# A change to a kernel

A Trainium2 kernel in raw Bass. Each change is traced through the code before it is run; then its result is given, and at the end why.

## The inputs

The reference program's inputs, by name, type and shape:

~~~text
x: float32 [16, 128, 256]
ctx_1024: float32 [16, 128, 256]
mask_BxS2_ff1: float32 [16, 128]
L0_xattn_Wq: float32 [256, 256]
L0_xattn_bq: float32 [256]
L0_xattn_Wk: float32 [256, 256]
L0_xattn_bk: float32 [256]
L0_xattn_Wv: float32 [256, 256]
L0_xattn_bv: float32 [256]
L0_xattn_Wo: float32 [256, 256]
L0_xattn_bo: float32 [256]
L0_ffn_Wr: float32 [256, 8]
L0_ffn_rb: float32 [8]
L0_ffn_W1: float32 [8, 256, 512]
L0_ffn_W2: float32 [8, 512, 256]
L0_ffn_W3: float32 [8, 256, 512]
L0_ffn_Ws1: float32 [256, 512]
L0_ffn_Ws2: float32 [512, 256]
L0_ffn_Ws3: float32 [256, 512]
L1_xattn_Wq: float32 [256, 256]
L1_xattn_bq: float32 [256]
L1_xattn_Wk: float32 [256, 256]
L1_xattn_bk: float32 [256]
L1_xattn_Wv: float32 [256, 256]
L1_xattn_bv: float32 [256]
L1_xattn_Wo: float32 [256, 256]
L1_xattn_bo: float32 [256]
L1_ffn_router_weight: float32 [16, 256]
L1_ffn_e_bias: float32 [16]
L1_ffn_gate_w: float32 [16, 128, 256]
L1_ffn_up_w: float32 [16, 128, 256]
L1_ffn_down_w: float32 [16, 256, 128]
L1_ffn_sh_gate_w: float32 [256, 256]
L1_ffn_sh_up_w: float32 [256, 256]
L1_ffn_sh_down_w: float32 [256, 256]
~~~

## The kernel

This version passes the check below. Parts that the changes do not touch are left out, as marked.

~~~python
from contextlib import ExitStack
import numpy as np
import concourse.bass as bass
from concourse import mybir
B, S, D = 16, 128, 256
HEADS, HD = 16, 16
P = 128
KT = D // P
BLK = 4
NBLK = B // BLK
TOK = B * S
N = BLK * S
GRP = 4
NG = HEADS // GRP
VW = 32
E0, E1 = 8, 16
TOP0, TOP1 = 2, 4
UNITS = 18
EPS = 1e-5
LOGIT_SCALE = 1.0 / 16.0
ROUTE_SCALE = 2.5
TILE = 256
TILES = (TOK * TOP0 + E0 * (TILE - 1)) // TILE
XW = D + 2
SHARED = UNITS - 2
BIG = 3.3895313892515355e38
def program(nc, x, ctxT, maskrow, tab_in, ident_in, aw, ab, arow, rw, rrow, fw, sort_in, empty_in, sorted_x, summed, out):
# ... lines 28 to 33 left out
    with ctx:
        def sb(stack, name, shape, dt):
            return stack.enter_context(nc.sbuf_tensor(name, shape, dt))
        def sem(name):
            return ctx.enter_context(nc.semaphore(name))
        xres = sb(ctx, "xres", [P, B, D], F32)
        xT_hi = sb(ctx, "xT_hi", [P, KT, TOK], F32R)
        xT_lo = sb(ctx, "xT_lo", [P, KT, TOK], F32R)
        ident = sb(ctx, "ident", [P, P], F32)
        stats = sb(ctx, "stats", [P, 2, BLK, 6], F32)
        meanvar = sb(ctx, "meanvar", [P, NBLK, BLK, 2], F32)
        std = sb(ctx, "std", [P, NBLK, BLK], F32)
        rstd = sb(ctx, "rstd", [P, NBLK, BLK], F32)
        shift = sb(ctx, "shift", [P, NBLK, BLK], F32)
        eps_col = sb(ctx, "eps_col", [P, 1], F32)
# ... lines 49 to 60 left out
        bo_row = [sb(ctx, f"bo_row{l}", [P, D], F32) for l in range(2)]
        NE, TOPS = [E0, E1], [TOP0, TOP1]
# ... lines 63 to 74 left out
        at = ExitStack()
# ... lines 76 to 79 left out
        aw_lo = sb(at, "aw_lo", [P, 4, KT, D], F32R)
        k_full = sb(at, "k_full", [P, 2, KT, N], F32)
        rope_b = sb(at, "rope_b", [P, 2, N], F32)
        qk = sb(at, "qk", [P, 2, N], F32)
        q_half = sb(at, "q_half", [P, 2, KT, 2, N], F32)
        v_full = sb(at, "v_full", [P, 2, BLK, HEADS, VW], F32)
        prob = sb(at, "prob", [P, 2, NG, N], F32)
# ... lines 87 to 100 stand in the diff
        w_raw = sb(ft, "w_raw", [P, 4, 1536], F32)
        w_hi = [sb(ft, f"w_hi{i}", [P, 1536], F32R) for i in range(2)]
        y_sb = sb(ft, "y_sb", [P, 2, 2, D], F32)
# ... lines 104 to 110 left out
        act_sb = sb(ft, "act_sb", [P, 2, N], F32)
        hid = sb(ft, "hid", [P, 2, N], F32)
        xn_all = sb(ft, "xn_all", [P, B, XW], F32)
# ... lines 114 to 134 left out
        bank = [ctx.enter_context(nc.psum_tensor(f"bank{i}", [P, 512], F32)) for i in range(8)]
        s_in = sem("s_in")
        s_ident = sem("s_ident")
        s_first = sem("s_first")
        s_x = [sem(f"s_x{n}") for n in range(NBLK)]
        s_store = sem("s_store")
        s_set = sem("s_set")
        s_vset = sem("s_vset")
        s_cols = sem("s_cols")
        s_picks = sem("s_picks")
        s_wsplit = [sem(f"s_route_split{l}") for l in range(2)]
        def stage_sems(names, l):
            return {n: sem(f"{n}_{l}") for n in names}
        LN = {n: sem(n) for n in ("ln_stat", "ln_var", "ln_std", "ln_rstd", "ln_xn", "ln_T", "ln_hi", "ln_lo")}
# ... lines 149 to 153 left out
        FF = [stage_sems(["w_in0", "w_in1", "w_hi", "w_lo", "up", "act", "hid", "hhi", "hlo", "y", "acc",
                          "route"], l) for l in range(2)]
        RT = {n: sem(n) for n in ("rprod", "rT", "rturn", "rcopy", "rfun_in", "rfun")}
        TS = stage_sems(["const_in", "const", "pick", "rank", "idx", "scatter", "tlabel", "w_in0", "w_in1",
                         "w_in2", "w_in3", "w_hi", "w_lo",
# ... lines 159 to 187 stand in the diff
        STEPS = 2 * NBLK
# ... lines 189 to 192 left out
        def unit_bank(l, m, item):
            if m == 0 and l == 0:
# ... lines 195 to 219 stand in the diff
                sp.dma_start(bo_row[0][:], arow[0][1:2, :].to_broadcast([P, D])).then_inc(s_in, 16)
                sp.dma_start(bias_col[1][:], ab[1]).then_inc(s_in, 16)
                sp.dma_start(bv_row[1][:], arow[1][0:1, :].to_broadcast([P, D])).then_inc(s_in, 16)
                sp.dma_start(bo_row[1][:], arow[1][1:2, :].to_broadcast([P, D])).then_inc(s_in, 16)
# ... lines 224 to 226 left out
            for l in range(2):
                a, f, J = AT[l], FF[l], JT[l]
                if l > 0:
                    sp.wait_ge(TS["w_lo"], 2 * TILES - 2)
                    sp.dma_start(ctx_raw[:], ctxT[:, :, 0:N]).then_inc(a["ctx_in"], 16)
                    sp.wait_ge(TS["ycopy"], TILES)
                for i, w in enumerate(W_ORDER[l]):
                    if l == 0 and i < 2:
                        continue
# ... lines 236 to 247 stand in the diff
                    sp.wait_ge(a["ctx_lo"], n + 1)
                    sp.dma_start(ctx_raw[:], ctxT[:, :, n * N + N:n * N + 2 * N]).then_inc(a["ctx_in"], 16)
                if l == 0:
                    sp.dma_start(empty_row[:], empty_in).then_inc(TS["const_in"], 16)
                    sp.wait_ge(TS["const_in"], 16)
                    for c in range(2):
                        dst = sorted_x.rearrange("(t c p) d -> c p t d", c=2, p=P)[c]
                        src = empty_row[:, c, :].unsqueeze(1).to_broadcast([P, TILES, XW])
                        sp.dma_start(dst, src).then_inc(TS["const_in"], 16)
# ... lines 257 to 266 stand in the diff
                        if isinstance(it, int) and it == 0:
# ... lines 268 to 270 left out
                        rows = sorted_x[ds(j * TILE, TILE), :] if not isinstance(it, int) else \
# ... lines 272 to 279 left out
                    if TILES % 2:
                        tile_x(PAIRS, 0)
                    continue
                with sp.Fori(1, HALF) as it:
                    for par in range(2):
# ... lines 285 to 301 stand in the diff
                nc.gpsimd.tensor_tensor(w_hi[par][:, 0:W], raw, zero_col[:].to_broadcast([P, W]),
                                        ALU.subtract).then_inc(f["w_hi"], 1)
                pool.wait_ge(f["w_hi"], it * 2 + par + 1)
                nc.gpsimd.tensor_tensor(w_lo[par][:, 0:W], w_raw[:, par, 0:W],
                                        w_hi[par][:, 0:W].bitcast(F32), ALU.subtract).then_inc(f["w_lo"], 1)
# ... lines 307 to 365 left out
            def split_routers():
              for l in range(2):
                nc.gpsimd.tensor_copy(route_wr[l][:, :, 0, :], route_w[l][:]).then_inc(s_wsplit[l], 1)
                pool.wait_ge(s_wsplit[l], 1)
                nc.gpsimd.tensor_tensor(route_wr[l][:, :, 1, :], route_w[l][:],
                                        route_wr[l][:, :, 0, :].bitcast(F32), ALU.subtract).then_inc(s_wsplit[l], 1)
            for l in range(2):
# ... lines 373 to 389 left out
                if l == 0:
# ... lines 391 to 411 stand in the diff
                with pool.Fori(1, HALF) as it:
                    for par in range(2):
                        pool.wait_ge(f["y"], (it * 2 + par - 1) * (2 * NBLK))
# ... lines 415 to 449 stand in the diff
                    act.wait_ge(FF[0]["y"], STEPS * 2)
                elif not (isinstance(it, int) and it == 0):
                    act.wait_ge(TS["down"], it * 4 + s - 3)
                nc.scalar.activation(w_hi4[s][:], w_raw4[s], ACT.Copy).then_inc(TS["w_hi"], 1)
# ... lines 454 to 501 left out
            for l in range(2):
                a, f, J = AT[l], FF[l], JT[l]
                def weights_high(steps):
                    for i in steps:
                        act.wait_ge(a[f"aw_in{i % 2}"], 16 * (i // 2 + 1))
                        nc.scalar.activation(aw_hi[:, W_ORDER[l][i]].rearrange("p k d -> p (k d)"), aw_raw[:, i % 2, :],
                                             ACT.Copy).then_inc(a["aw_hi"], 1)
# ... lines 509 to 547 left out
                def attend():
                    context_high(1)
                    low_copy(0)
                    for b in range(B + 2):
# ... lines 552 to 561 left out
                        if b + 1 < B:
# ... lines 563 to 580 stand in the diff
                    weights_high(range(KV_WEIGHTS))
# ... lines 582 to 593 stand in the diff
                nc.scalar.activation(logit[:, :, 0:E], prods[:, :, 0, :], ACT.Copy,
                                     scale=LOGIT_SCALE if l == 0 else 1.0).then_inc(RT["rcopy"], 1)
                def router_function():
                    act.wait_ge(RT["rfun_in"], l + 1)
# ... lines 598 to 604 left out
                if l == 0:
# ... lines 606 to 618 left out
                    tile_out(*divmod(TILES - 1, 2))
# ... lines 620 to 622 left out
                with act.Fori(1, HALF) as it:
# ... lines 624 to 658 stand in the diff
                done = [0]
# ... lines 660 to 749 left out
            def sort_tokens(V, link, picked):
                E = E0
# ... lines 752 to 798 left out
            def tiles_back(n):
                dve.wait_ge(s_x[n], 32)
                rows = xres[:, BLK * n:BLK * (n + 1), :]
                nc.vector.tensor_tensor(rows, xn_all[:, BLK * n:BLK * (n + 1), 0:D], rows, ALU.add).then_inc(TS["add"], 1)
                dve.wait_ge(TS["add"], n + 1)
# ... lines 804 to 833 left out
            def first_constants():
                dve.wait_ge(s_in, 16 * 10)
                nc.vector.tensor_scalar(mask_b[:], mask_f, 1.0, -BIG, ALU.not_equal, ALU.mult).then_inc(s_vset, 1)
                nc.vector.tensor_scalar(mask_col[:], mask_col[:], 1.0, -BIG, ALU.not_equal, ALU.mult).then_inc(s_vset, 1)
                nc.vector.tensor_scalar(q_bias[:], quarter_col[:], bias_col[1][:, 3:4], None, ALU.mult).then_inc(s_vset, 1)
# ... lines 839 to 848 left out
            def pick_rows():
                nc.vector.tensor_copy(pick[:], pick_col[:].unsqueeze(2).to_broadcast([P, GRP, P])).then_inc(s_picks, 1)
            for l in range(2):
                a, f, J = AT[l], FF[l], JT[l]
                def weights_low(steps):
                    for i in steps:
                        w = W_ORDER[l][i]
                        dve.wait_ge(a["aw_hi"], i + 1)
                        nc.vector.tensor_tensor(aw_lo[:, w].rearrange("p k d -> p (k d)"), aw_raw[:, i % 2, :],
                                                aw_hi[:, w].rearrange("p k d -> p (k d)").bitcast(F32),
                                                ALU.subtract).then_inc(a["aw_lo"], 1)
# ... lines 860 to 885 left out
                def values(m, item):
                    h = (V0, V1).index(item)
                    if m == 0:
                        dve.wait_ge(a["vset"], 2)
                    dve.wait_ge(a["vps"], 2 * m + h + 1)
                    src = bank[unit_bank(l, m, item)]
                    for c in range(2):
                        nc.vector.tensor_tensor(v_full[:, m % 2, 2 * h + c, :, 0:HD],
                                                src[:, D * c:D * (c + 1)].rearrange("p (h d) -> p h d", h=HEADS),
                                                bv_row[l][:].rearrange("p (h d) -> p h d", h=HEADS),
                                                ALU.add).then_inc(a["v"], 1)
# ... lines 897 to 917 left out
                def output_low(b):
                    dve.wait_ge(a["ohi"], b + 1)
                    nc.vector.tensor_tensor(oT_lo[:, b % 2].rearrange("p k t -> p (k t)"), bank[7][:, 0:KT * P],
                                            oT_hi[:, b % 2].rearrange("p k t -> p (k t)").bitcast(F32),
                                            ALU.subtract).then_inc(a["olo"], 1)
                def residual(b):
# ... lines 924 to 929 stand in the diff
                        if b >= 2:
                            output_low(b - 2)
# ... lines 932 to 937 stand in the diff
                            made_item(made[0], made[1])
                        if b >= 2:
# ... lines 940 to 973 stand in the diff
                def between(ls, j):
# ... lines 975 to 999 left out
                for ls in range(STEPS - 2, STEPS):
# ... lines 1001 to 1019 stand in the diff
                                        (left[0](k), right[1](k)))]
                for i, (lh, rh) in enumerate(pairs):
                    last = nc.tensor.matmul(dst, lh, rh, start=(i == 0), stop=(i == len(pairs) - 1))
                return last
# ... lines 1024 to 1118 left out
            for l in range(2):
                a, f, J = AT[l], FF[l], JT[l]
                def unit(m, item):
                    u = unit_no(m, item)
                    w, r = (K_W, Q_W)[item in (Q0, Q1)], u % 2
                    def wt(part):
                        return lambda k: part[:, w, k, P * r:P * (r + 1)]
                    if item in (K0, K1):
# ... lines 1127 to 1132 stand in the diff
                def values(m, item):
                    pe.wait_ge(a["ctx_lo"], m + 1)
                    h = (V0, V1).index(item)
                    for c in range(2):
                        rows = slice(P * (2 * h + c), P * (2 * h + c + 1))
                        last = products(bank[unit_bank(l, m, item)][:, D * c:D * (c + 1)],
                                        (lambda k: ctx_hi[:, k, rows], lambda k: ctx_lo[:, k, rows]),
# ... lines 1140 to 1146 stand in the diff
                def scores(b):
                    n, c = divmod(b, BLK)
# ... lines 1149 to 1172 left out
                def scores_turned(b):
                    n, c = divmod(b, BLK)
                    if b >= 1:
                        pe.wait_ge(a["exp"], NG * b)
                    if b >= 2:
                        pe.wait_ge(a["olo"], b - 1)
                    if b >= 3:
                        pe.wait_ge(a["xadd"], b - 2)
# ... lines 1181 to 1186 stand in the diff
                            rows = slice(32 * r, 32 * r + 32)
                            nc.tensor.matmul(bank[4 + r][:, 256 * u:256 * u + 256], k_full[rows, n % 2, u, cols],
                                             q_half[rows, n % 2, u, :, cols], start=(u == 0), stop=False)
                    pe.wait_ge(a["lowcopy"], b + 1)
                    for h in range(GRP):
                        for r in range(NG):
                            rows = slice(32 * r, 32 * r + 32)
                            last = nc.tensor.matmul(bank[4 + r][:, S * h:S * (h + 1)], pick[rows, h, :],
# ... lines 1195 to 1201 stand in the diff
                    elif item in (K0, K1):
                        pe.wait_ge(a["kk"], 2 * m + unit_no(m, item) % 2 + 1)
                    else:
                        pe.wait_ge(a[f"q{unit_no(m, item) % 2}set"], 2 * m + 2)
# ... lines 1206 to 1251 left out
                def attend():
                    scores(0)
                    lows_turned(0)
                    for b in range(B + 2):
# ... lines 1256 to 1261 left out
                            weighed(b - 1)
# ... lines 1263 to 1268 stand in the diff
                            turned_back(b - 1)
                        if b >= 2:
                            projected(b - 2)
# ... lines 1272 to 1310 stand in the diff
                    for i, (p, k) in enumerate(pairs):
                        last = nc.tensor.matmul(bank[4 + n % 2][0:2 * E, :], route_wr[l][:, k].rearrange("p c e -> p (c e)"),
                                                p, start=(i == 0), stop=(i == len(pairs) - 1))
                    last.then_inc(RT["rprod"], 1)
                def router_turn(n):
                    pe.wait_ge(RT["rT"], NBLK * l + n + 1)
                    for t in range(BLK):
                        at_col = 2 * E * (BLK * n + t)
# ... lines 1319 to 1333 stand in the diff
                    experts(l, f, J, 0, True, True)
                    pe.wait_ge(f["acc"], STEPS * BLK)
# ... lines 1336 to 1354 left out
def kernel(**inputs):
# ... lines 1356 to 1382 left out
        cols = [b["k"], b["q"], b["k"][partner], b["q"][partner]]
# ... lines 1384 to 1386 left out
    rows = [np.arange(E0) * TILE, (np.arange(E0)[None, :] < np.arange(E0)[:, None]).reshape(-1), np.arange(TILES)]
# ... lines 1388 to 1396 left out
    def unit(linear, gated, out):
        return np.concatenate([flat(linear), flat(gated), flat(out)], axis=1)
# ... lines 1399 to 1413 left out
    sorted_x = nc.dram_tensor("sorted_x", (TILES * TILE, XW), _mybir.dt.float32, kind="Internal").ap()
    summed = nc.dram_tensor("summed", (1 + TOK + TILE, D), _mybir.dt.float32, kind="Internal").ap()
# ... lines 1416 to 1420 left out
~~~

## The check

Each version is built for the chip and then run in the instruction-level simulator with its race detector on. The run must end, and the outputs must be finite and agree with the reference within bounds. A version can fail by a data race, a semaphore race, a deadlock, NaN or inf, wrong values, a read of memory that it has not written, or a refusal by the build. The simulator fills memory that was never written with NaN and refuses most reads of bytes that still belong to an earlier tile. The race detector takes semaphore waits and drains, with what follows from them, as order. Queue order serves between TensorE's matmuls and transposes, except in the row-tile case below; on another engine it does not order a compute instruction's write after an earlier compute instruction's read, whatever the distance. It also counts as data races, when nothing orders them, two engines on one PSUM bank and 32-partition quadrant, reads included; two matmuls from different row tiles of one tiling mode into one bank and quadrant; and two Pool instructions in which different Q7 cores both read or both write the same 16 partitions, the cores being counted from each operand's start partition. A wait on an engine's compute instruction covers its earlier compute instructions. Most reads of SBUF or PSUM bytes last written under another tensor's name are refused, padding included.

## Change 1, to the kernel above

~~~diff
--- before.py
+++ after.py
@@ -87,14 +87,14 @@
         low_col = sb(at, "low_col", [P, 2, P], F32)
         low_row = sb(at, "low_row", [P, 2, P], F32)
         pick = sb(at, "pick", [P, GRP, P], F32)
+        at_gap = sb(at, "at_gap", [P, 4136], F32)
         rden = sb(at, "rden", [P, 2, HEADS], F32)
-        at_gap = sb(at, "at_gap", [P, 1600], F32)
         o_turned = sb(at, "o_turned", [P, 2, N], F32)
         o_sb = sb(at, "o_sb", [P, 2, HEADS, HD], F32)
         oT_hi = sb(at, "oT_hi", [P, 2, KT, P], F32R)
         oT_lo = sb(at, "oT_lo", [P, 2, KT, P], F32R)
         xn = sb(at, "xn", [P, 2, BLK, D], F32)
-        mask_f = xn[:].rearrange("p a b d -> p (a b d)")
+        mask_f = at_gap[:, 16:16 + TOK]
         aw_raw = sb(at, "aw_raw", [P, 2, KT * D], F32)
         at.close()
         ft = ExitStack()
@@ -159,29 +159,30 @@
                          "x_in0", "x_in1", "xT", "xhi", "xlo", "up", "act", "hid", "hhi", "hlo", "down", "ycopy",
                          "y_out0", "y_out1", "add"], "tile")
         def ln_bank(m, n, k):
-            return (4 if m == 2 else 0) + 2 * (n % 2) + k
+            if m % 2:
+                return (6, 5)[k] if n == NBLK - 1 else 4 + k
+            if n < 2:
+                return 6 + k if m else 2 * n + k
+            return 4 + k
         NSORT = P + E0 + E0 * E0 + TILES + 1
         PAIRS = TILES // 2
         NW = 4
         JT = [2, 1]
-        Q_W, K_W, V_W, O_W = range(4)
-        W_FROM = [[0, 2, 4, 5], [0, 1, 2, 3]]
+        O_W, Q_W, K_W, V_W = range(4)
+        W_FROM = [[5, 0, 2, 4], [3, 0, 1, 2]]
         W_ORDER = [[K_W, Q_W, V_W, O_W], [K_W, V_W, Q_W, O_W]]
         KV_WEIGHTS = 2
         PAIR = [r ^ 1 for r in range(32)]
-        K0, K1, Q0, Q1, V0, V1 = "k0", "k1", "q0", "q1", "v0", "v1"
+        K0, K1, Q0, Q1, V0, V1, X0, X1 = "k0", "k1", "q0", "q1", "v0", "v1", "x0", "x1"
         def build_at(b):
-            early = {0: (1, K0, K1), 1: (1, Q0, Q1), 2: (1, V0, V1)}
-            if b in early:
-                return early[b]
-            n, s = divmod(b, BLK)
-            if s == 3 and n + 2 < NBLK:
-                return n + 2, K0, V0
-            if s == 0 and n + 1 < NBLK:
-                return n + 1, K1, V1
-            if s == 1 and n + 1 < NBLK:
-                return n + 1, Q0, Q1
+            m, s = divmod(b, BLK)
+            if b == 3 or b == 7:
+                return m + 2, X0, X1
+            if m + 1 < NBLK and s < 3:
+                return (m + 1,) + ((K0, K1), (Q0, Q1), (V0, V1))[s]
             return None
+        def next_norm(b):
+            return {11: 0, 12: 1, 15: 2}.get(b)
         def unit_no(m, item):
             return 4 * m + (K0, K1, Q0, Q1).index(item)
         HALF = UNITS // 2
@@ -195,25 +196,25 @@
                 return {K0: 4, K1: 5, Q0: 6, Q1: 7, V0: 4, V1: 5}[item]
             if m == 0:
                 return {K0: 0, K1: 1, V0: 2, V1: 3, Q0: 4, Q1: 5}[item]
-            if m == 1:
-                return {K0: 4, K1: 5, Q0: 4, Q1: 5, V0: 4, V1: 5}[item]
-            return {K0: 4, V0: 5, K1: 4, V1: 5, Q0: 4, Q1: 5}[item]
+            return {K0: 4, K1: 5, V0: 4, V1: 5, Q0: 4, Q1: 5}[item]
         block = ctx.enter_context(nc.Block())
         @block.sync
         def _(sp):
-            for n in range(NBLK):
+            def load_x(n):
                 sp.dma_start(xres[:, BLK * n:BLK * (n + 1), :],
                              x[BLK * n:BLK * (n + 1)].rearrange("b s d -> s b d")).then_inc(s_x[n], 16)
-                if n == 0:
-                    sp.dma_start(ident[:], ident_in).then_inc(s_ident, 16)
+            load_x(0)
+            sp.dma_start(ident[:], ident_in).then_inc(s_ident, 16)
             sp.dma_start(ctx_raw[:], ctxT[:, :, 0:N]).then_inc(AT[0]["ctx_in"], 16)
             sp.dma_start(aw_raw[:, 0, :], aw[0][:, W_FROM[0][W_ORDER[0][0]], :]).then_inc(AT[0]["aw_in0"], 16)
             sp.dma_start(aw_raw[:, 1, :], aw[0][:, W_FROM[0][W_ORDER[0][1]], :]).then_inc(AT[0]["aw_in1"], 16)
+            load_x(1)
             sp.dma_start(rope_tab[:], tab_in).then_inc(s_first, 16)
             sp.dma_start(bias_col[0][:], ab[0]).then_inc(s_first, 16)
             sp.dma_start(bv_row[0][:], arow[0][0:1, :].to_broadcast([P, D])).then_inc(s_first, 16)
+            load_x(2)
+            load_x(3)
             def later_constants():
-                sp.wait_ge(LN["ln_lo"], 2 * NBLK)
                 sp.dma_start(mask_f, maskrow.to_broadcast([P, TOK])).then_inc(s_in, 16)
                 sp.dma_start(mask_col[:], maskrow.rearrange("o (b t) -> (o t) b", t=S),
                              allow_slow_non_contiguous=True).then_inc(s_in, 16)
@@ -236,12 +237,12 @@
                     if i >= 2:
                         sp.wait_ge(a["aw_lo"], i - 1)
                     sp.dma_start(aw_raw[:, i % 2, :], aw[l][:, W_FROM[l][w], :]).then_inc(a[f"aw_in{i % 2}"], 16)
-                    if l == 1 and i == 1:
-                        for q in range(2):
-                            sp.wait_ge(TS[f"y_out{q}"], 32 * ((TILES + 1 - q) // 2))
-                        for n in range(NBLK):
-                            src = summed[1 + N * n:1 + N * (n + 1), :].rearrange("(b s) d -> s b d", s=S)
-                            sp.dma_start(xn_all[:, BLK * n:BLK * (n + 1), 0:D], src).then_inc(s_x[n], 16)
+                if l == 1:
+                    for q in range(2):
+                        sp.wait_ge(TS[f"y_out{q}"], 32 * ((TILES + 1 - q) // 2))
+                    for n in range(NBLK):
+                        src = summed[1 + N * n:1 + N * (n + 1), :].rearrange("(b s) d -> s b d", s=S)
+                        sp.dma_start(xn_all[:, BLK * n:BLK * (n + 1), 0:D], src).then_inc(s_x[n], 16)
                 if l == 0:
                     later_constants()
                 for n in range(NBLK - 1):
@@ -257,10 +258,13 @@
                     dst = summed[1:1 + TOK + TILE, :].rearrange("(p r) d -> p r d", p=P)
                     src = empty_row[:, 0, 0:D].unsqueeze(1).to_broadcast([P, (TOK + TILE) // P, D])
                     sp.dma_start(dst, src).then_inc(TS["const_in"], 16)
-                sp.wait_ge(a["xadd"], B)
+                sp.wait_ge(a["vps"], 2 * NBLK)
+                sp.wait_ge(a["proj"], 4 * NBLK)
                 for par in range(2):
                     sp.dma_start(w_raw[:, par, 0:768 * J], fw[l][par + (0 if l else SHARED), :, :]).then_inc(f[f"w_in{par}"], 16)
                 if l == 0:
+                    sp.wait_ge(LN["ln_lo"], 2 * NBLK)
+                    sp.wait_ge(a["aw_lo"], NW)
                     sp.dma_start(sort_c[:], sort_in).then_inc(TS["const_in"], 16)
                     def tile_x(it, q):
                         j = it * 2 + q
@@ -285,17 +289,18 @@
                         sp.wait_ge(f["w_lo"], it * 2 + par - 1)
                         src = fw[l][ds(it * 2 + par, 1), :, :].rearrange("u p c -> p (u c)")
                         sp.dma_start(w_raw[:, par, 0:768 * J], src).then_inc(f[f"w_in{par}"], 16)
-            sp.wait_ge(FF[1]["acc"], UNITS * NBLK * BLK)
-            sp.dma_start(out.rearrange("b s d -> s b d"), xres[:]).then_inc(s_store, 16)
-            sp.wait_ge(s_store, 16)
+            for n in range(NBLK):
+                sp.wait_ge(FF[1]["acc"], ((UNITS - 1) * NBLK + n + 1) * BLK)
+                sp.dma_start(out[BLK * n:BLK * (n + 1)].rearrange("b s d -> s b d"),
+                             xres[:, BLK * n:BLK * (n + 1), :]).then_inc(s_store, 16)
+            sp.wait_ge(s_store, 16 * NBLK)
         @block.gpsimd
         def _(pool):
-            def add_bias(m, bo, a):
-                for n in range(NBLK):
-                    pool.wait_ge(LN["ln_xn"], 4 * (NBLK * m + n) + 4)
-                    rows = xres[:, BLK * n:BLK * (n + 1), :]
-                    nc.gpsimd.tensor_tensor(rows, rows, bo[:].unsqueeze(1).to_broadcast([P, BLK, D]),
-                                            ALU.add).then_inc(a["xbo"], 1)
+            def add_bias(m, n, bo, a):
+                pool.wait_ge(LN["ln_xn"], 4 * (NBLK * m + n) + 4)
+                rows = xres[:, BLK * n:BLK * (n + 1), :]
+                nc.gpsimd.tensor_tensor(rows, rows, bo[:].unsqueeze(1).to_broadcast([P, BLK, D]),
+                                        ALU.add).then_inc(a["xbo"], 1)
             def split_unit(f, it, par, W):
                 pool.wait_ge(f[f"w_in{par}"], it * 16 + 16)
                 raw = w_raw[:, par, 0:W]
@@ -391,21 +396,25 @@
                     context_low(a, 0)
                     for item in (K0, K1, Q0, Q1):
                         rotate(0, item)
-                if l == 0:
-                    pool.wait_ge(s_in, 16 * 10)
-                    split_routers()
-                add_bias(2 * l, bo_row[l], a)
                 context_low(a, 1)
                 for b in range(B):
                     made = build_at(b)
                     for item in made[1:] if made and l == 0 else ():
-                        if item not in (V0, V1):
+                        if item in (K0, K1, Q0, Q1):
                             rotate(made[0], item)
-                    if b in (2, 5):
+                    if b in (2, 6):
                         context_low(a, 2 + b // 4)
-                pool.wait_ge(a["xadd"], B)
-                for par in range(2):
-                    split_unit(f, 0, par, 768 * JT[l])
+                    if b == 1 and l == 0:
+                        pool.wait_ge(s_in, 16 * 10)
+                    if b in (1, 3, 5, 9):
+                        add_bias(2 * l, (1, 3, 5, 9).index(b), bo_row[l], a)
+                    if l == 0 and b == 10:
+                        split_routers()
+                    if b == 13:
+                        pool.wait_ge(a["turn"], 12)
+                        split_unit(f, 0, 0, 768 * JT[l])
+                pool.wait_ge(a["turn"], B)
+                split_unit(f, 0, 1, 768 * JT[l])
                 if l == 0:
                     sorting()
                     continue
@@ -415,35 +424,27 @@
                         split_unit(f, it, par, 768 * JT[l])
         @block.scalar
         def _(act):
-            def ln_act(m, xn_of=lambda n, t: xn[:, n % 2, t, :]):
-                def deviation(n):
-                    act.wait_ge(LN["ln_var"], 4 * (NBLK * m + n) + 4)
-                    nc.scalar.activation(std[:, n, :], meanvar[:, n, :, 1], ACT.Sqrt,
-                                         bias=eps_col[:]).then_inc(LN["ln_std"], 1)
-                def router_copy(n):
-                    rows = slice(0, 2 * NE[m // 2])
-                    act.wait_ge(RT["rprod"], NBLK * (m // 2) + n + 1)
-                    if n >= 2:
-                        act.wait_ge(RT["rturn"], NBLK * (m // 2) + n - 1)
-                    nc.scalar.activation(act_sb[rows, n % 2, :], bank[4 + n % 2][rows, :], ACT.Copy).then_inc(RT["rT"], 1)
-                deviation(0)
-                for n in range(NBLK + 1):
-                    if n < NBLK:
-                        act.wait_ge(LN["ln_rstd"], 2 * (NBLK * m + n) + 2)
-                        for t in range(BLK):
-                            nc.scalar.activation(xn_of(n, t), xres[:, BLK * n + t, :], ACT.Identity,
-                                                 bias=shift[:, n, t:t + 1],
-                                                 scale=rstd[:, n, t:t + 1]).then_inc(LN["ln_xn"], 1)
-                    for k in range(KT if n else 0):
-                        act.wait_ge(LN["ln_T"], 2 * (NBLK * m + n) + k - 1)
-                        nc.scalar.activation(xT_hi[:, k, N * (n - 1):N * n], bank[ln_bank(m, n - 1, k)][:],
-                                             ACT.Copy).then_inc(LN["ln_hi"], 1)
-                    if n + 1 < NBLK:
-                        deviation(n + 1)
-                    if m % 2 and n >= 2:
-                        router_copy(n - 2)
-                if m % 2:
-                    router_copy(NBLK - 1)
+            def deviation(m, n):
+                act.wait_ge(LN["ln_var"], 4 * (NBLK * m + n) + 4)
+                nc.scalar.activation(std[:, n, :], meanvar[:, n, :, 1], ACT.Sqrt,
+                                     bias=eps_col[:]).then_inc(LN["ln_std"], 1)
+            def normal(m, n):
+                act.wait_ge(LN["ln_rstd"], 2 * (NBLK * m + n) + 2)
+                for t in range(BLK):
+                    dst = xn_all[:, BLK * n + t, 0:D] if m == 1 else xn[:, n % 2, t, :]
+                    nc.scalar.activation(dst, xres[:, BLK * n + t, :], ACT.Identity, bias=shift[:, n, t:t + 1],
+                                         scale=rstd[:, n, t:t + 1]).then_inc(LN["ln_xn"], 1)
+            def high(m, n):
+                for k in range(KT):
+                    act.wait_ge(LN["ln_T"], 2 * (NBLK * m + n) + k + 1)
+                    nc.scalar.activation(xT_hi[:, k, N * n:N * (n + 1)], bank[ln_bank(m, n, k)][:],
+                                         ACT.Copy).then_inc(LN["ln_hi"], 1)
+            def router_copy(l, n):
+                rows = slice(0, 2 * NE[l])
+                act.wait_ge(RT["rprod"], NBLK * l + n + 1)
+                if n >= 2:
+                    act.wait_ge(RT["rturn"], NBLK * l + n - 1)
+                nc.scalar.activation(act_sb[rows, n % 2, :], bank[4 + n % 2][rows, :], ACT.Copy).then_inc(RT["rT"], 1)
             def tile_weights_high(it, s):
                 act.wait_ge(TS[f"w_in{s}"], it * 16 + 16)
                 if s == 2 and isinstance(it, int) and it == 0:
@@ -563,18 +564,47 @@
                             low_copy(b + 1)
                         made, before = build_at(b), build_at(b - 1) if b else None
                         for item in before[1:] if before and l == 0 else ():
-                            if item not in (V0, V1):
+                            if item in (Q0, Q1):
                                 unit_out(before[0], item)
                         for item in made[1:] if made and l == 1 else ():
-                            if item not in (V0, V1):
+                            if item in (K0, K1, Q0, Q1):
                                 unit_out(made[0], item)
-                        if b in (2, 5):
+                        if made and made[1] == X0:
+                            high(2 * l, made[0])
+                        if next_norm(b) is not None:
+                            high(2 * l + 1, next_norm(b))
+                        if l == 1 and b == 1:
+                            deviation(2, 2)
+                            deviation(2, 3)
+                        if b in (2, 6):
+                            normal(2 * l, 2 + b // 4)
                             context_high(2 + b // 4)
+                        if b == 10:
+                            if l == 0:
+                                act.wait_ge(s_vset, 3)
+                            deviation(2 * l + 1, 0)
+                            deviation(2 * l + 1, 1)
+                        if b in (11, 12):
+                            normal(2 * l + 1, b - 11)
+                        if b == 13:
+                            deviation(2 * l + 1, 2)
+                        if b == 14:
+                            normal(2 * l + 1, 2)
+                        if b == B:
+                            router_copy(l, 0)
+                            router_copy(l, 1)
                 if l == 0:
-                    ln_act(0)
+                    deviation(0, 0)
+                    normal(0, 0)
                     context_high(0)
-                    weights_high(range(NW))
-                    for item in (K0, K1, Q0, Q1):
+                    weights_high(range(2))
+                    high(0, 0)
+                    for n in range(1, NBLK):
+                        deviation(0, n)
+                    normal(0, 1)
+                    weights_high(range(2, NW))
+                    high(0, 1)
+                    for item in (Q0, Q1):
                         unit_out(0, item)
                 else:
                     context_high(0)
@@ -582,12 +612,21 @@
                     act.wait_ge(s_vset, 3)
                     for item in (K0, K1):
                         unit_out(0, item)
-                    ln_act(2)
                     weights_high(range(KV_WEIGHTS, NW))
+                    deviation(2, 0)
+                    normal(2, 0)
+                    high(2, 0)
+                    deviation(2, 1)
+                    normal(2, 1)
                     for item in (Q0, Q1):
                         unit_out(0, item)
+                    high(2, 1)
                 attend()
-                ln_act(2 * l + 1, (lambda n, t: xn[:, n % 2, t, :]) if l else (lambda n, t: xn_all[:, BLK * n + t, 0:D]))
+                deviation(2 * l + 1, NBLK - 1)
+                router_copy(l, 2)
+                normal(2 * l + 1, NBLK - 1)
+                high(2 * l + 1, NBLK - 1)
+                router_copy(l, 3)
                 act.wait_ge(RT["rturn"], NBLK * (l + 1))
                 E = NE[l]
                 prods = bank[7][:, 0:B * 2 * E].rearrange("p (b c e) -> p b c e", b=B, c=2)
@@ -624,35 +663,24 @@
                     experts(f, J, it, False)
         @block.vector
         def _(dve):
-            def ln_dve(m, ready):
-                def statistics(n):
-                    ready(n)
-                    for t in range(BLK):
-                        nc.vector.bn_stats(stats[:, n % 2, t, :], xres[:, BLK * n + t, :]).then_inc(LN["ln_stat"], 1)
-                    for t in range(BLK):
-                        dve.wait_ge(LN["ln_stat"], 4 * (NBLK * m + n) + t + 1)
-                        nc.vector.bn_aggr(meanvar[:, n, t, :], stats[:, n % 2, t, :]).then_inc(LN["ln_var"], 1)
-                def low(n):
-                    for k in range(KT):
-                        dve.wait_ge(LN["ln_hi"], 2 * (NBLK * m + n) + k + 1)
-                        cols = slice(N * n, N * (n + 1))
-                        nc.vector.tensor_tensor(xT_lo[:, k, cols], bank[ln_bank(m, n, k)][:],
-                                                xT_hi[:, k, cols].bitcast(F32), ALU.subtract).then_inc(LN["ln_lo"], 1)
-                def scales(n):
-                    dve.wait_ge(LN["ln_std"], (NBLK * m + n) + 1)
-                    nc.vector.reciprocal(rstd[:, n, :], std[:, n, :]).then_inc(LN["ln_rstd"], 1)
-                    dve.wait_ge(LN["ln_rstd"], 2 * (NBLK * m + n) + 1)
-                    nc.vector.scalar_tensor_tensor(out=shift[:, n, :], in0=meanvar[:, n, :, 0], scalar=-1.0,
-                                                   in1=rstd[:, n, :], op0=ALU.mult, op1=ALU.mult).then_inc(LN["ln_rstd"], 1)
-                statistics(0)
-                scales(0)
-                for n in range(NBLK):
-                    if n + 1 < NBLK:
-                        statistics(n + 1)
-                        scales(n + 1)
-                    if n >= 1:
-                        low(n - 1)
-                low(NBLK - 1)
+            def statistics(m, n):
+                for t in range(BLK):
+                    nc.vector.bn_stats(stats[:, n % 2, t, :], xres[:, BLK * n + t, :]).then_inc(LN["ln_stat"], 1)
+                for t in range(BLK):
+                    dve.wait_ge(LN["ln_stat"], 4 * (NBLK * m + n) + t + 1)
+                    nc.vector.bn_aggr(meanvar[:, n, t, :], stats[:, n % 2, t, :]).then_inc(LN["ln_var"], 1)
+            def scales(m, n):
+                dve.wait_ge(LN["ln_std"], (NBLK * m + n) + 1)
+                nc.vector.reciprocal(rstd[:, n, :], std[:, n, :]).then_inc(LN["ln_rstd"], 1)
+                dve.wait_ge(LN["ln_rstd"], 2 * (NBLK * m + n) + 1)
+                nc.vector.scalar_tensor_tensor(out=shift[:, n, :], in0=meanvar[:, n, :, 0], scalar=-1.0,
+                                               in1=rstd[:, n, :], op0=ALU.mult, op1=ALU.mult).then_inc(LN["ln_rstd"], 1)
+            def low(m, n):
+                for k in range(KT):
+                    dve.wait_ge(LN["ln_hi"], 2 * (NBLK * m + n) + k + 1)
+                    cols = slice(N * n, N * (n + 1))
+                    nc.vector.tensor_tensor(xT_lo[:, k, cols], bank[ln_bank(m, n, k)][:],
+                                            xT_hi[:, k, cols].bitcast(F32), ALU.subtract).then_inc(LN["ln_lo"], 1)
             def route(l, f):
                 E, K = NE[l], TOPS[l]
                 W = E + 8 - K
@@ -924,6 +952,9 @@
                     dve.wait_ge(a["xbo"], b // BLK + 1)
                     dve.wait_ge(a["wo"], b + 1)
                     nc.vector.tensor_tensor(xres[:, b, :], bank[6][:, 0:D], xres[:, b, :], ALU.add).then_inc(a["xadd"], 1)
+                def next_statistics(n):
+                    dve.wait_ge(a["xadd"], BLK * (n + 1))
+                    statistics(2 * l + 1, n)
                 def attend():
                     lowest(0)
                     for b in range(B + 2):
@@ -932,6 +963,8 @@
                         if b + 1 < B:
                             lowest(b + 1)
                         made = build_at(b)
+                        if made and made[1] == X0:
+                            made = None
                         if 1 <= b <= B:
                             output(b - 1)
                         if made:
@@ -940,34 +973,74 @@
                             residual(b - 2)
                         if made:
                             made_item(made[0], made[2])
+                        if b in (3, 7):
+                            low(2 * l, 2 + b // 4)
+                        if next_norm(b) is not None:
+                            low(2 * l + 1, next_norm(b))
+                        if l == 1 and b < 2:
+                            tiles_back(2 + b)
+                            statistics(2, 2 + b)
+                        if l == 1 and b == 2:
+                            scales(2, 2)
+                            scales(2, 3)
+                        if l == 0 and b == 6:
+                            first_constants()
+                        if b == 10:
+                            next_statistics(0)
+                            next_statistics(1)
+                        if b == 11:
+                            scales(2 * l + 1, 0)
+                            scales(2 * l + 1, 1)
+                        if b == 13:
+                            next_statistics(2)
+                        if b == 14:
+                            scales(2 * l + 1, 2)
                 if l == 0:
-                    ln_dve(0, lambda n: dve.wait_ge(s_x[n], 16))
+                    for n in range(2):
+                        dve.wait_ge(s_x[n], 16)
+                        statistics(0, n)
+                        if n == 0:
+                            scales(0, 0)
                     weights_low(range(2))
+                    low(0, 0)
                     picks()
                     pick_rows()
                     dve.wait_ge(s_first, 16 * 3)
                     for item in (K0, K1):
                         unit_build(0, item)
-                    weights_low(range(2, NW))
+                    for n in range(2, NBLK):
+                        dve.wait_ge(s_x[n], 16)
+                        statistics(0, n)
+                    for n in range(1, NBLK):
+                        scales(0, n)
                     for item in (Q0, Q1):
                         unit_build(0, item)
+                    weights_low(range(2, NW))
+                    low(0, 1)
                     for item in (V0, V1):
                         values(0, item)
-                    first_constants()
                 else:
                     dve.wait_ge(a["ctx_hi"], 1)
                     nc.vector.tensor_tensor(ctx_lo[:], ctx_raw[:], ctx_hi[:].bitcast(F32),
                                             ALU.subtract).then_inc(a["ctx_lo"], 1)
-                    weights_low(range(KV_WEIGHTS))
+                    weights_low(range(NW))
+                    pick_rows()
+                    tiles_back(0)
+                    statistics(2, 0)
+                    scales(2, 0)
+                    tiles_back(1)
+                    statistics(2, 1)
+                    low(2, 0)
+                    scales(2, 1)
                     for item in (V0, V1):
                         values(0, item)
-                    ln_dve(2, tiles_back)
-                    weights_low(range(KV_WEIGHTS, NW))
-                    pick_rows()
                     for item in (Q0, Q1):
                         unit_build(0, item)
+                    low(2, 1)
                 attend()
-                ln_dve(2 * l + 1, lambda n: dve.wait_ge(a["xadd"], BLK * (n + 1)))
+                next_statistics(NBLK - 1)
+                scales(2 * l + 1, NBLK - 1)
+                low(2 * l + 1, NBLK - 1)
                 dve.wait_ge(RT["rturn"], NBLK * (l + 1))
                 parts = route(l, f)
                 next(parts)
@@ -1001,19 +1074,13 @@
                     acc(f, HALF - 1, ls, range(BLK), False)
         @block.tensor
         def _(pe):
-            def ln_pe(m, xn_of=lambda n, t: xn[:, n % 2, t, :], then=lambda n: None):
-                for n in range(NBLK):
-                    pe.wait_ge(LN["ln_xn"], 4 * (NBLK * m + n) + 4)
-                    if n >= 2:
-                        pe.wait_ge(LN["ln_lo"], 2 * (NBLK * m + n) - 2)
-                    for k in range(KT):
-                        for t in range(BLK):
-                            last = nc.tensor.transpose(bank[ln_bank(m, n, k)][:, P * t:P * (t + 1)],
-                                                       xn_of(n, t)[:, P * k:P * (k + 1)], ident[:])
-                        last.then_inc(LN["ln_T"], 1)
-                    if n >= 1:
-                        then(n - 1)
-                then(NBLK - 1)
+            def rows_turned(m, n, k):
+                pe.wait_ge(LN["ln_xn"], 4 * (NBLK * m + n) + 4)
+                for t in range(BLK):
+                    src = xn_all[:, BLK * n + t, 0:D] if m == 1 else xn[:, n % 2, t, :]
+                    last = nc.tensor.transpose(bank[ln_bank(m, n, k)][:, P * t:P * (t + 1)],
+                                               src[:, P * k:P * (k + 1)], ident[:])
+                last.then_inc(LN["ln_T"], 1)
             def products(dst, left, right, finish=True):
                 pairs = [(lh, rh) for k in range(KT)
                          for lh, rh in ((left[0](k), right[0](k)), (left[1](k), right[0](k)),
@@ -1127,6 +1194,7 @@
                         pe.wait_ge(a["ctx_lo"], m + 1)
                         right = (lambda k: ctx_hi[:, k, :], lambda k: ctx_lo[:, k, :])
                     else:
+                        pe.wait_ge(LN["ln_lo"], 2 * (NBLK * 2 * l + m + 1))
                         cols = slice(N * m, N * (m + 1))
                         right = (lambda k: xT_hi[:, k, cols], lambda k: xT_lo[:, k, cols])
                     products(bank[unit_bank(l, m, item)][:], (wt(aw_hi), wt(aw_lo)), right).then_inc(a["proj"], 1)
@@ -1140,7 +1208,9 @@
                                         (lambda k: aw_hi[:, V_W, k, :], lambda k: aw_lo[:, V_W, k, :]))
                     last.then_inc(a["vps"], 1)
                 def make_item(m, item):
-                    if item in (V0, V1):
+                    if item in (X0, X1):
+                        rows_turned(2 * l, m, (X0, X1).index(item))
+                    elif item in (V0, V1):
                         values(m, item)
                     else:
                         unit(m, item)
@@ -1181,6 +1251,8 @@
                     made = build_at(b - 1) if b else None
                     for item in made[1:] if made else ():
                         banks_read(made[0], item)
+                    if b and next_norm(b - 1) is not None:
+                        pe.wait_ge(LN["ln_lo"], 2 * (NBLK * (2 * l + 1) + next_norm(b - 1) + 1))
                     cols = slice(S * c, S * (c + 1))
                     for u in range(KT):
                         for r in range(NG):
@@ -1195,7 +1267,9 @@
                                                     low_row[rows, b % 2, :], start=False, stop=(h == GRP - 1))
                     last.then_inc(a["turn"], 1)
                 def banks_read(m, item):
-                    if item in (V0, V1):
+                    if item in (X0, X1):
+                        pe.wait_ge(LN["ln_lo"], 2 * (NBLK * 2 * l + m) + (X0, X1).index(item) + 1)
+                    elif item in (V0, V1):
                         pe.wait_ge(a["v"], 4 * m + 2 * (V0, V1).index(item) + 2)
                     elif l == 0:
                         pe.wait_ge(a["rope"], 3 * unit_no(m, item) + 2)
@@ -1263,6 +1337,12 @@
                         if made:
                             pe.wait_ge(a["exp"], NG * b + 1)
                             make_item(made[0], made[1])
+                        if next_norm(b) is not None:
+                            pe.wait_ge(a["exp"], NG * b + 1)
+                            rows_turned(2 * l + 1, next_norm(b), 0)
+                        if b == B:
+                            pe.wait_ge(s_wsplit[l], 2)
+                            router_products(0)
                         if b + 1 < B:
                             lows_turned(b + 1)
                         if 1 <= b <= B:
@@ -1272,39 +1352,16 @@
                         if made:
                             pe.wait_ge(a["exp"], NG * b + 2)
                             make_item(made[0], made[2])
+                        if next_norm(b) is not None:
+                            pe.wait_ge(a["exp"], NG * b + 2)
+                            rows_turned(2 * l + 1, next_norm(b), 1)
+                        if b == B:
+                            router_products(1)
                         if 1 <= b <= B:
                             output_turned(b - 1)
-                if l == 0:
-                    pe.wait_ge(s_ident, 16)
-                    ln_pe(0)
-                    pe.wait_ge(LN["ln_lo"], 2 * NBLK)
-                    for item, w in ((K0, 1), (K1, 1), (Q0, 2), (Q1, 2)):
-                        pe.wait_ge(a["aw_lo"], w)
-                        unit(0, item)
-                    pe.wait_ge(a["aw_lo"], NW)
-                    for item in (V0, V1):
-                        banks_read(0, {V0: K0, V1: K1}[item])
-                        values(0, item)
-                else:
-                    pe.wait_ge(a["aw_lo"], KV_WEIGHTS)
-                    for item in (K0, K1, V0, V1):
-                        make_item(0, item)
-                    ln_pe(2)
-                    pe.wait_ge(LN["ln_lo"], 2 * NBLK * 3)
-                    pe.wait_ge(a["aw_lo"], NW)
-                    unit(0, Q0)
-                    unit(0, Q1)
-                    pe.wait_ge(s_vset, 3)
-                pe.wait_ge(s_cols, 4)
-                pe.wait_ge(s_picks, l + 1)
-                for item in (K0, K1, Q0, Q1, V0, V1):
-                    banks_read(0, item)
-                attend()
                 E = NE[l]
                 def router_products(n):
                     pe.wait_ge(LN["ln_lo"], 2 * (NBLK * (2 * l + 1) + n + 1))
-                    if n == 0:
-                        pe.wait_ge(s_wsplit[l], 2)
                     if n >= 2:
                         pe.wait_ge(RT["rT"], NBLK * l + n - 1)
                     pairs = [(p[:, k, N * n:N * (n + 1)], k) for k in range(KT) for p in (xT_hi, xT_lo)]
@@ -1319,15 +1376,50 @@
                         last = nc.tensor.transpose(bank[7][:, at_col:at_col + 2 * E],
                                                    act_sb[0:2 * E, n % 2, P * t:P * (t + 1)], ident[0:2 * E, 0:2 * E])
                     last.then_inc(RT["rturn"], 1)
-                def router(n):
-                    router_products(n)
-                    if n >= 1:
-                        router_turn(n - 1)
-                    if n == NBLK - 1:
-                        router_turn(n)
-                ln_pe(2 * l + 1, (lambda n, t: xn[:, n % 2, t, :]) if l else (lambda n, t: xn_all[:, BLK * n + t, 0:D]),
-                      router)
+                if l == 0:
+                    pe.wait_ge(s_ident, 16)
+                    for k in range(KT):
+                        rows_turned(0, 0, k)
+                    pe.wait_ge(a["aw_lo"], 2)
+                    for item in (K0, K1, Q0, Q1):
+                        unit(0, item)
+                    for k in range(KT):
+                        rows_turned(0, 1, k)
+                    pe.wait_ge(a["aw_lo"], NW)
+                    for item in (V0, V1):
+                        banks_read(0, {V0: K0, V1: K1}[item])
+                        values(0, item)
+                else:
+                    pe.wait_ge(a["aw_lo"], KV_WEIGHTS)
+                    for item in (K0, K1, V0, V1):
+                        unit(0, item) if item in (K0, K1) else values(0, item)
+                    for k in range(KT):
+                        rows_turned(2, 0, k)
+                    pe.wait_ge(a["aw_lo"], NW)
+                    unit(0, Q0)
+                    unit(0, Q1)
+                    for k in range(KT):
+                        banks_read(0, (X0, X1)[k])
+                        rows_turned(2, 1, k)
+                pe.wait_ge(s_cols, 4)
+                pe.wait_ge(s_picks, l + 1)
+                for item in (K0, K1, Q0, Q1, V0, V1, X0, X1):
+                    banks_read(0, item)
+                for item in (X0, X1):
+                    banks_read(1, item)
+                attend()
+                router_turn(0)
+                router_turn(1)
+                router_products(2)
+                pe.wait_ge(a["xadd"], B)
                 up(l, f, J, 0, 0, True)
+                for k in range(KT):
+                    if k == 1:
+                        pe.wait_ge(RT["rT"], NBLK * l + 2)
+                    rows_turned(2 * l + 1, NBLK - 1, k)
+                router_turn(2)
+                router_products(3)
+                router_turn(3)
                 if l == 0:
                     ranks()
                     pe.wait_ge(TS["pick"], 3)
~~~

### Trace

1. The diff, in order.
- `at_gap` grows to 4136 and moves before `rden`; `mask_f` becomes `at_gap[:, 16:16 + TOK]`.
- `ln_bank` is rewritten over banks 0-7. Weight order, `build_at` (items X0, X1) and `unit_bank` change; `next_norm` is added (b=11→0, 12→1, 15→2).
- SP: x loads are spread out, `w_in` DMAs wait on `vps`/`proj`, and the output leaves in four blocks.
- Pool: `add_bias`, `split_routers` and the first `split_unit` move into the attention loop.
- ACT, DVE, PE: the layer norms become pieces called from `attend`; `router_products(0)` and `(1)` run at b=16; `up` runs before the last norm block.

2. Is `mask_f` overwritten before it is read? It is read by the first op of `first_constants`, which waits `s_in` 160 and raises `s_vset`. `xn_all` is written by ACT `normal(1, 0)` at b=11, behind `act.wait_ge(s_vset, 3)` at b=10. `at_gap` holds 4136 floats against `xn_all`'s 16*258=4128. Exact offsets depend on left-out allocations. The read itself closes on `s_vset`.

3. Is an `xn` slot overwritten early? `normal(2l, 2)` at b=2 writes slot 0. ACT passed `high(2l, 0)` earlier, which waits `ln_T` for both halves of block 0, so PE has read the slot. Block 3 at b=6 follows `high(2l, 1)` in the same way. Closed.

4. Layer norm counts: in `high`, `ln_T >= 2*(4m+n)+k+1`; for m=0, n=0 the values are 1, 2; for m=3, n=3 they are 31, 32. PE increments once per `rows_turned`, in the order m then n. DVE `low` follows with the same values from `ln_hi`. In the loop, blocks 2 and 3 of the even norm come at b=3 and 7, odd blocks 0, 1, 2 at 11, 12, 15, and block 3 after. The increments keep their order on each engine.

5. First-norm banks. For m=2, blocks 0 and 1 both take banks 6, 7. `banks_read(0, (X0, X1)[k])` waits `ln_lo >= 2*8+k+1` before block 1 overwrites them. For m=0 they take 0, 1 and 2, 3. X blocks 2 and 3 use banks 4, 5 after `exp` NG*b+1 and NG*b+2, and the next `scores_turned` calls `banks_read`. Closed.

6. ACT's `unit_out` for K items at layer 0 is dropped. Its body and `rotate` are left out, so whether anything depended on that call cannot be settled; no verdict rests on it.

7. Early `split_unit(f, 0, 0)`: it waits `turn` 12, and `w_in0` was issued after `vps` 8 and `proj` 16. All projections except O are then finished, and `scores_turned` for blocks 0-2 has run. Moving `O_W` to index 0 suggests which bytes must survive, but the offsets rest on left-out lines. The second half waits `turn` 16.

8. Odd norm in banks 4, 5, first trip. At b=11 PE writes bank 4 after `exp` 45 and bank 5 after `exp` 46. At b=12 `scores_turned(12)` rewrites banks 4-7, guarded by `if b and next_norm(b - 1) is not None: pe.wait_ge(LN["ln_lo"], ...)`, with threshold 2*(4*(2l+1)+0+1). At b=13 the same line covers block 1. Both close.

9. Last trip: b=15 gives `next_norm(15) == 2`. PE runs `rows_turned(2l+1, 2, 0)` into bank 4 after `exp` 61 and `rows_turned(2l+1, 2, 1)` into bank 5 after `exp` 62. The guard of step 8 for this block would sit in a `scores_turned(16)`, but B=16 and batch 16 does not exist. What then protects bank 4 at b=16?

10. PE at b=16: `weighed(15)`, then `if b == B: pe.wait_ge(s_wsplit[l], 2)` and `router_products(0)`, which writes `bank[4 + n % 2]`, that is bank 4. Its printed waits: `ln_lo >= 2*(4*(2l+1)+0+1)`, which is 10 for l=0. That is block 0, met since b=11. Block 2, half 0 would need 2*(4+2)+1 = 13. `s_wsplit` comes from Pool at b=10. The `rT` wait applies only for `n >= 2`.

11. The readers of block 2's transposes in bank 4 at b=15: ACT `high(2l+1, 2)` with k=0, and DVE `low(2l+1, 2)` with k=0, which follows `ln_hi`. PE's `rows_turned` at b=15 waits `exp` 61 and 62, and `high` waits on its `ln_T`, so those exps must precede `high` on ACT. `weighed(15)` needs the probabilities of batch 15, hence `exp` 64. That says nothing about `high` issued afterwards, still less about DVE's `low`.

12. Could another wait order them by transitivity? The `olo` wait implied by `projected(14)` would, since DVE issues `output_low(14)` at b=16 after `low`. But `projected(b - 2)` comes after `router_products(0)`. It covers `router_products(1)` on bank 5, not bank 4. `turned_back(15)` also comes later. A wait on `output(14)` would not help: DVE issues `output(b - 1)` before `low` at b=15. Waits inside the left-out `weighed` and lines 1256-1261 predate `next_norm` and have no visible reason to name block 2. So PE's write to bank 4 has no printed order after ACT's and DVE's reads. The Trainium skill's PSUM page says two engines on one bank and quadrant at once raise a collision; the router writes rows 0 to 2E-1, quadrant 0 included, while the readers take all 128 partitions.

13. The tail. `router_products(2)` into bank 4 waits `rT` 4l+1. `rows_turned(2l+1, 3, 0)` into bank 6 follows `xadd` B; k=1 into bank 5 waits `rT` 4l+2. `router_products(3)` waits `ln_lo` for block 3, which frees bank 5. These close. The output DMAs wait `acc` ((17*4)+n+1)*4, ending at 288 = 18*16, and `s_store` 64 matches four DMAs.

14. Weighing. Waits and counts elsewhere agree, and no cycle is visible. The strongest fault is bank 4 at b=16 in layer 0: `router_products(0)` may overwrite block 2's transposes while ACT and DVE still read them. Wrong values may follow, but the race detector would meet the unordered pair first. The forecast is a data race.

Verdict before the run: it fails with a data race (chance of passing: 14 in 100).

### Result

The version deadlocked.

~~~text
DeadlockException: Deadlock detected!
simulate(): machine quiescent with 37 timeline(s) still parked — deadlock:
  core 0 I-1151: parked on SemWait { wait: SyncWait { sync_type: semaphore, id: 140, ant_name: Some("lowT_0"), wait_mode: sem_ge_imm, wait_value: Some(13), wait_reg: None }, receive_overhead_ns: 8 }
  core 0 I-2519: parked on SemWait { wait: SyncWait { sync_type: semaphore, id: 147, ant_name: Some("oback_0"), wait_mode: sem_ge_imm, wait_value: Some(11), wait_reg: None }, receive_overhead_ns: 7 }
[cut]
~~~

## Trying a fix

The message, cut after two waits, shows lowT_0 below 13 and oback_0 below 11. Those counts likely belong to ACT's `low_copy(12)` and DVE's `output(10)`, both in trip 11. PE raises them through `lows_turned(12)` and `turned_back(10)`, but the added `rows_turned(1, 0, 0)` precedes both and waits `ln_xn` 20. ACT's `normal(1, 0)` follows `low_copy(12)` and even `high(1, 0)`; DVE's `scales(1, 0)` follows `output(10)`: a cycle. `11: 0` set it off, and `12: 1` repeats it. Transposes need a trip after their `normal`, as block 2 has (14, then 15). Entries 12 and 13 move all three engines and the bank guard together. Separately, steps 9 to 12 show bank 4 unguarded at trip 16; waiting `ln_lo` 14 (30 in layer 1) supplies that guard.

~~~diff
--- before.py
+++ after.py
@@ -183,5 +183,5 @@
             return None
         def next_norm(b):
-            return {11: 0, 12: 1, 15: 2}.get(b)
+            return {12: 0, 13: 1, 15: 2}.get(b)
         def unit_no(m, item):
             return 4 * m + (K0, K1, Q0, Q1).index(item)
@@ -1343,4 +1343,5 @@
                         if b == B:
                             pe.wait_ge(s_wsplit[l], 2)
+                            pe.wait_ge(LN["ln_lo"], 2 * (NBLK * (2 * l + 1) + 3))
                             router_products(0)
                         if b + 1 < B:
~~~

Trip 11 now reaches `lows_turned(12)` and `turned_back(10)` without the norm, so `scales` and `normal` can run before trip 12 transposes block 0; block 1 follows at 13. Counts keep their order. The new wait names work that PE already fed at trip 15, so it closes no cycle. The risk is what the deadlock hid: early `w_raw`, `w_hi` and `act_sb` writes over attention tensors whose offsets rest on left-out lines, and layer 1. Chance of passing: 66 in 100.

The patched version passed the check.

The pass confirms the cycle and its cure, not on a chip. The `ln_lo` line only adds a wait and cannot free a deadlock, so the new trips in `next_norm` are what cured it. No run tried the new trips in `next_norm` without the `ln_lo` line, so the bank 4 fault is not proven. Blocks 0 and 1 are transposed a trip later. Bank 4 needs only 13; 14 also waits for bank 5's half. "Transposes need a trip after their `normal`" is too strong: `scales` and `normal` moved earlier could serve. The try guessed, with "likely", which instructions were parked, since the lines that hold those waits are left out. The cycle does not need that guess: ACT's `high(1, 0)` waits for `rows_turned(1, 0, 0)`, which waits for `normal(1, 0)`, and the printed code issues `normal(1, 0)` after `high(1, 0)` on ACT.

## Why change 1 failed

Each engine meets its semaphore waits in program order, so a wait can be met only if its increment does not itself depend on that wait, through queue order and the waits of other engines. Before the change the odd norm ran after `attend()`; there `ln_act` issued block n's rows before `high` of block n-1, and `ln_dve` issued `scales` before `low`. A chip would hang too: the Trainium skill's page on debugging hangs names unsatisfiable semaphore waits as a cause.

The trace in hindsight. Step 4 listed "blocks 0, 1, 2 at 11, 12, 15" and closed on "The increments keep their order on each engine". Order within each engine does not exclude a cycle between them. Step 8 counted `exp` 45 for that transpose but never tested the `ln_xn` wait inside `rows_turned`, although step 2 had noted `normal(1, 0)` at b=11. Reading ACT's trip 11 top to bottom shows `high` above `normal`, and DVE's shows `low` above `scales`. So step 14's "no cycle is visible" is false, as is step 10's claim that 10 is "met since b=11": in the failing version it is never met.

The bank 4 suspicion of steps 9 to 12 was not reported, as the run stops earlier; step 14's "the race detector would meet the unordered pair first" is therefore false too. The patched version orders that pair by waiting for both halves of block 2.

To carry over. When a producer and consumer chain is folded into one software-pipelined loop over several engines, walk one trip on every engine in issue order and check that each wait's increment stands ahead of any wait that depends on it.
